# A change to a kernel

A Trainium2 kernel in raw Bass. Each change is traced through the code before it is run; then its result is given, and at the end why.

## The inputs

From the reference program:

~~~python
kernel_name = 'mk_seq_postln_d2_jaxref_r4_7ae0bc'
~~~

The reference program's inputs, by name, type and shape:

~~~text
L0_attn_x: float32 [2, 1024, 512]
L0_attn_cos: float32 [1024, 32]
L0_attn_sin: float32 [1024, 32]
L0_attn_Wq: float32 [512, 512]
L0_attn_Wk: float32 [512, 512]
L0_attn_Wv: float32 [512, 512]
L0_attn_Wo: float32 [512, 512]
L0_ffn_gate_up_packed: int32 [2816, 64]
L0_ffn_gate_up_scales: float16 [4, 2816]
L0_ffn_down_packed: int32 [512, 176]
L0_ffn_down_scales: float16 [11, 512]
L1_attn_Wq: float32 [32, 512]
L1_attn_Wk: float32 [32, 512]
L1_attn_Wog: float32 [512, 512]
L1_attn_Wig: float32 [512, 512]
L1_attn_Wo: float32 [512, 512]
L1_attn_g_norm_w: float32 [512]
L1_ffn_router_weight: float32 [512]
L1_ffn_router_bias: float32 [1]
L1_ffn_w1: float32 [512, 2048]
L1_ffn_b1: float32 [2048]
L1_ffn_w2: float32 [2048, 512]
L1_ffn_b2: float32 [512]
~~~

## The kernel

This version passes the check below. Parts that the changes do not touch are left out, as marked.

~~~python
from contextlib import ExitStack
import concourse.bass as bass
from concourse import mybir
F32 = mybir.dt.float32
F32R = mybir.dt.float32r
F16 = mybir.dt.float16
I32 = mybir.dt.int32
U16 = mybir.dt.uint16
ALU = mybir.AluOpType
ACT = mybir.ActivationFunctionType
AX = mybir.AxisListType
ds = bass.ds
P = 128
NB = 2
T = 1024
C = 512
KC = C // P
BLK = 512
TB = BLK // P
NBLK = NB * T // BLK
# ... lines 21 to 53 left out
class Constants:
    def __init__(self, nc, ctx):
        def sb(name, shape, dt=F32):
            return ctx.enter_context(nc.sbuf_tensor(name, shape, dt))
        self.ident = sb("ident", [P, P])
        self.ones = sb("ones", [P, P])
        self.before = sb("before", [P, P])
# ... lines 61 to 95 left out
class Carried:
    def __init__(self, nc, ctx):
        self.nc = nc
        size = 202 * 1024 + 64
        self.at = aligned(nc.sbuf_base)
        ctx.enter_context(nc.sbuf_tensor("arena", [P, size // 4], F32))
        self.ps = ctx.enter_context(nc.psum_tensor("ps", [P, 8, 512], F32))
        put = self.put
# ... lines 104 to 117 left out
    def put(self, name, shape, at, dt=F32):
        return self.nc.alloc_sbuf_tensor_at(name, shape, dt, offset=self.at + int(at * 1024))
def linear_attention(nc, x_in, xT, wT, gu_packed, gu_scales, dn_packed, dn_scales, dn_parts, carried, const):
    ctx, sems = ExitStack(), []
    ctx.callback(clear_semaphores, nc, sems)
    with ctx:
        def sb(name, shape, dt=F32):
            return ctx.enter_context(nc.sbuf_tensor(name, shape, dt))
        def sem(name):
            sems.append(nc.alloc_semaphore(name))
            return sems[-1]
        put = carried.put
# ... lines 130 to 170 left out
        ps = carried.ps
        KV, SMALL, PROJ, GROUP, ROWS_T = 0, 1, 4, 4, 0
# ... lines 173 to 249 left out
        def _(sp):
# ... lines 251 to 267 left out
            def rows_of(n, tiles, s):
                first, last = TB * n + tiles[0], TB * n + tiles[-1] + 1
# ... lines 270 to 312 left out
        def _(act):
            def x_high(n):
# ... lines 315 to 317 left out
                cols = slice(2 * P, BLK) if n == 0 else slice(0, BLK)
# ... lines 319 to 433 left out
        def _(dve):
# ... lines 435 to 440 left out
            def x_low(n):
                dve.wait_ge(s_xth, n + 1)
                cols = slice(2 * P, BLK) if n == 0 else slice(0, BLK)
# ... lines 444 to 641 left out
        def _(pe):
# ... lines 643 to 646 left out
            def tile_kv(b, n, weights=(WK, WV)):
                i = NT * b + n
                h, t = n // TB, n % TB
                bank = PROJ + 2 * (n % 2)
# ... lines 651 to 805 left out
class FinishRows:
    def __init__(self, nc, x, y, junk, const, sb, sem):
        self.x, self.y, self.junk, self.const = x, y, junk, const
        self.ss = sb("ss", [P, TB])
        self.ms = sb("fms", [P, TB])
# ... lines 811 to 817 left out
        self.s_ss = sem("squares_summed")
        self.s_ms = sem("mean_square_ready")
        self.s_rms = sem("rms_ready")
# ... lines 821 to 830 left out
    def squares(self, act, b, tiles):
        act.wait_ge(self.s_ye, TB * (b + 1))
        act.wait_ge(self.s_ms, b)
        for t in tiles:
            act.wait_ge(self.s_ss, TB * b + t)
            act.activation(self.junk[:, :], self.y[:, t, :], ACT.Square, accum_out=self.ss[:, t:t + 1]).then_inc(self.s_ss, 1)
    def mean_square(self, dve, b):
        dve.wait_ge(self.s_ss, TB * b + TB)
        dve.tensor_scalar(self.ms[:, :], self.ss[:, :], 1.0 / C, RMS_EPS, ALU.mult, ALU.add).then_inc(self.s_ms, 1)
    def inverse_rms(self, pool, b):
        pool.wait_ge(self.s_ms, b + 1)
        pool.tensor_tensor(self.rms[:, :], self.ms[:, :], self.const.minus_half[:, :], ALU.pow).then_inc(self.s_rms, 1)
    def residual(self, dve, b, t):
        if t == 0:
            dve.wait_ge(self.s_rms, b + 1)
        x = self.x[b]
        dve.scalar_tensor_tensor(out=x[:, t, :], in0=self.y[:, t, :], scalar=self.rms[:, t:t + 1], in1=x[:, t, :],
                                 op0=ALU.mult, op1=ALU.add).then_inc(self.s_r, 1)
# ... lines 849 to 854 left out
    def variance(self, dve, b):
# ... lines 856 to 860 left out
        dve.tensor_scalar(self.var[:, :], self.mv[:, :, 1], LN_EPS, None, ALU.add).then_inc(self.s_var, 1)
    def inverse_std(self, pool, b):
        pool.wait_ge(self.s_var, b + 1)
        pool.tensor_tensor(self.rstd[:, :], self.var[:, :], self.const.minus_half[:, :], ALU.pow).then_inc(self.s_rstd, 1)
# ... lines 865 to 871 left out
    def normalise(self, dve, b, t):
# ... lines 873 to 875 left out
        dve.tensor_scalar(x[:, t, :], x[:, t, :], self.mv[:, t, 0:1], self.rstd[:, t:t + 1], ALU.subtract,
                          ALU.mult).then_inc(self.s_out, 1)
# ... lines 878 to 880 left out
GLA_EPS = 1e-5
# ... lines 882 to 885 left out
def feed_forward_to_end(nc, carried, dn_packed, dn_parts, wqkT, wogT, wigT, woT, norm_w, router_w, router_b, x3, score,
# ... lines 887 to 889 left out
    with ctx:
        def sb(name, shape, dt=F32):
            return ctx.enter_context(nc.sbuf_tensor(name, shape, dt))
        def sem(name):
            sems.append(nc.alloc_semaphore(name))
            return sems[-1]
# ... lines 896 to 899 left out
        put = carried.put
# ... lines 901 to 912 left out
        scale_hi = [put(f"scale_hi{i}", [P, C], at_, F16) for i, at_ in enumerate((184, 185, 198, 199))]
# ... lines 914 to 920 left out
        o_hi = put("o_hi", [P, KC, BLK], 132, F32R)
        o_lo = put("o_lo", [P, KC, BLK], 140, F32R)
# ... lines 923 to 926 left out
        k_end = put("k_end", [P, TB, DK], 74)
        pair_t = [put(f"pair_t{i}", [P, 2, P], 150 + i) for i in range(2)]
# ... lines 929 to 935 stand in the diff
        decay = put("decay", [P, 4, TB, DK], 196)
        qx, qs, kx, ks = (put(name, [P, TB, DK], 198 + i / 2) for i, name in enumerate(("qx", "qs", "kx", "ks")))
# ... lines 938 to 944 stand in the diff
        junk_own = put("junk_own", [P, P], 64)
        nw = sb("norm_w_sb", [P, KC])
        q_max = sb("q_max", [P, TB])
# ... lines 948 to 954 stand in the diff
        mv = sb("gmv", [P, TB, 2])
        var = sb("gvar", [P, TB])
# ... lines 957 to 970 left out
        m_raw = [put(f"mw_raw{i}", [P, 2, C], at_) for i, at_ in enumerate((8, 12, 72))]
# ... lines 972 to 977 left out
        h_hi = [put(f"mh_hi{i}", [P, BLK], at_, F32R) for i, at_ in enumerate((188, 190, 102))]
        h_lo = [put(f"mh_lo{i}", [P, BLK], 194 + 2 * i, F32R) for i in range(HS)]
        h = [put(f"mh{i}", [P, BLK], at_) for i, at_ in enumerate((200, 84))]
# ... lines 981 to 998 left out
        ps = carried.ps
        TOK, Y, F, AS, BC, OT = 3, 4, 5, 6, 6, 7
# ... lines 1001 to 1033 left out
        s_at = sem("scores_masked")
        s_su = sem("state_update_done")
        s_s = sem("state_ready")
# ... lines 1037 to 1045 stand in the diff
        s_go = sem("go_done")
        s_sg = sem("gsilu_done")
        s_p = sem("p_ready")
        s_ph = sem("p_hi_done")
        s_pl = sem("p_lo_done")
        s_pll = sem("last_p_lo_done")
        s_y = sem("gy_done")
        s_ms = sem("gmean_square_ready")
        s_rms = sem("grms_ready")
# ... lines 1055 to 1063 left out
        s_sc = sem("scores_kept")
# ... lines 1065 to 1127 left out
        rows = FinishRows(nc, x, y_sb, f_junk, const, sb, sem)
        block = ctx.enter_context(nc.Block())
        LAST = NBLK - 1
# ... lines 1131 to 1145 left out
                return first_tokens[:, :, :]
            return ps[:, token_bank(n), :].rearrange("p (t f) -> p t f", t=TB)[:, :, 0:2 * DK]
        def gate_bank(n, m):
# ... lines 1149 to 1154 stand in the diff
            return 2 + t % 2 if n == LAST else Y
        def x_bank(k, c):
            return FG + c if k <= NBLK + 1 else F
        NPL = NB * NT8 // 2
# ... lines 1159 to 1247 left out
        def _(act):
            def weight_high(i):
                act.wait_ge(s_w[i], 32 if i == WQK else 16)
                act.activation(w_hi[i][:, :, :], w_raw[i][:, :, :], ACT.Copy).then_inc(s_wh, 1)
            def x_high(k, c):
                act.wait_ge(s_tp, KC * (k - 1) + c + 1)
                act.activation(xt_hi[k % 2][:, c, :], ps[:, x_bank(k, c), :], ACT.Copy).then_inc(s_xth, 1)
# ... lines 1255 to 1260 left out
            def first_group(b, j, part):
# ... lines 1262 to 1267 left out
                act.activation(acc[part][u // 2 % 2][:, :], ps[:, FG, :], ACT.Copy, scale=gu_scale[:, part * IT + j, 0:1]).then_inc(s_g0, 1)
# ... lines 1269 to 1274 left out
            def f_high(k):
                act.wait_ge(s_h, k + 1)
                act.wait_ge(s_dn, max(0, k - HS + 1))
                act.activation(f_hi[k % HS][:, :], f_sg[k % 2][:, :], ACT.Copy).then_inc(s_hh, 1)
            def take_qk(n):
                act.wait_ge(s_qk, n + 1)
                act.wait_ge(s_sum, n)
                act.activation(qk_f[:, :], ps[:, qk_bank(n), :], ACT.Copy).then_inc(s_qkf, 1)
            def take_first_tokens():
                act.wait_ge(s_tok, 1)
                act.activation(first_tokens[:, :, :], ps[:, token_bank(0), :].rearrange("p (t f) -> p t f", t=TB)[:, :, 0:2 * DK],
                               ACT.Copy).then_inc(s_tkc, 1)
# ... lines 1287 to 1302 left out
            def take_pairs(n, t):
                i = TB * n + t
                act.wait_ge(s_ftt, i + 1)
                if n:
                    act.wait_ge(s_pl, KC * n - 2)
                if i >= 2:
                    act.wait_ge(s_o, i - 1)
                act.activation(pair_t[t % 2][0:2 * DK, :, :].rearrange("d a n -> d (a n)"), ps[0:2 * DK, feature_bank(n, t), 0:2 * P], ACT.Copy).then_inc(s_pt, 1)
            def take_queries(n, t):
                i = TB * n + t
                act.wait_ge(s_ftt, i + 1)
# ... lines 1314 to 1353 stand in the diff
                act.wait_ge(s_nw, 16)
                act.wait_ge(s_w[WO], 16)
                for c in chunks_of_c:
                    act.activation(w_hi[WO][:, c, :], w_raw[WO][:, c, :], ACT.Copy, scale=nw[:, c:c + 1]).then_inc(s_fold, 1)
            def p_high(n, m):
                act.wait_ge(s_p, KC * n + m + 1)
                act.wait_ge(s_y, TB * n)
                act.activation(p_hi[:, m, :], sg[m][:, :], ACT.Copy).then_inc(s_ph, 1)
            def upper_half(n):
                act.wait_ge(m_w[n % SLOTS], 16 * (n // SLOTS + 1))
                if n < 2:
                    act.wait_ge(s_go, KC * LAST)
                elif n < 8:
                    act.wait_ge(s_go, KC * NBLK)
# ... lines 1368 to 1376 left out
                act.activation(m_hi[n][:, :, :], raw(n), ACT.Copy).then_inc(m_wh, 1)
            def pair_weights(b):
                act.wait_ge(s_sc, 2 * b + 2)
                tiles = slice(NT8 * b, NT8 * (b + 1))
                act.activation(pair[:, tiles, 1], routed[:, tiles], ACT.Sigmoid).then_inc(s_sig, 1)
            def take_scores(b, bank):
                act.wait_ge(s_bc, b + 1)
                act.activation(scores[b][:, :].rearrange("p (a n) -> p a n", a=2), ps[:, bank:bank + 2, :], ACT.Copy).then_inc(s_sb, 1)
            def selected_high(b):
                for c in range(KC):
                    act.wait_ge(m_tp, KC * b + c + 1)
                    act.activation(mxt_hi[:, c, :], ps[:, H + c, :], ACT.Copy).then_inc(m_xth, 1)
            for b in range(NBLK):
                for j in range(IT):
# ... lines 1391 to 1412 left out
                    else:
                        act.activation(late_y[:, :], ps[:, LATE_Y, :], ACT.Copy).then_inc(s_ly, 1)
# ... lines 1415 to 1420 left out
                    if b == LAST and j == SQUARES_LAST:
                        rows.squares(act, b - 1, range(TB))
                    elif 0 < b < LAST and j in (TAKE, TAKE + 1):
                        rows.squares(act, b - 1, range(2 * (j - TAKE), 2 * (j - TAKE) + 2))
# ... lines 1425 to 1431 left out
            rows.take(act, LAST, 0, ps[:, FY, :], s_dn)
            for n in range(NBLK):
                for t in range(TB):
# ... lines 1435 to 1437 left out
                    if n == 0 and t == 0:
                        for u in range(1, TB):
                            rows.take(act, LAST, u, ps[:, FY + u, :], s_dn)
# ... lines 1441 to 1446 left out
                    elif n == 0 and t == 1:
                        rows.squares(act, LAST, range(2, TB))
                    elif n == 0 and t == 2:
                        weight_high(WOG)
                    elif n == 0 and t == 3:
# ... lines 1452 to 1476 stand in the diff
                    softplus(n + 1)
                silu(n, 0)
# ... lines 1479 to 1499 left out
            for b in range(NB):
                if b:
                    selected_high(b)
                for j in range(FT + 1):
                    if j < FT:
# ... lines 1505 to 1511 left out
                        act.activation(h_hi[j % HS][:, :], h[j % 2][:, :], ACT.Copy).then_inc(m_hh, 1)
# ... lines 1513 to 1521 left out
            for t in range(TB - 1):
# ... lines 1523 to 1525 left out
                act.activation(m_shift[:, t:t + 1], m_neg[:, t:t + 1], ACT.Copy, scale=m_rstd[:, t:t + 1]).then_inc(m_sf, 1)
# ... lines 1527 to 1530 left out
        def _(dve):
            def x_low(k, c):
                dve.wait_ge(s_xth, KC * (k - 1) + c + 1)
                dve.tensor_tensor(xt_lo[k % 2][:, c, :], ps[:, x_bank(k, c), :], xt_hi[k % 2][:, c, :].bitcast(F32), ALU.subtract).then_inc(s_xtl, 1)
# ... lines 1535 to 1540 left out
            def late_rows(u):
                r = x[LAST][:, TB - 1, :]
                if u == 12:
                    r = x[LAST][:, TB - 2, :]
                    dve.tensor_scalar(r, r, carried.last_mv[:, 0:1], carried.last_rstd[:, :], ALU.subtract, ALU.mult).then_inc(s_late, 1)
                elif u == 9:
                    dve.wait_ge(s_ly, 1)
                    dve.tensor_tensor(r, late_y[:, :], r, ALU.add).then_inc(s_late, 1)
# ... lines 1549 to 1551 left out
                elif u == 11:
# ... lines 1553 to 1556 left out
                    dve.tensor_scalar(carried.late_var[:, :], carried.late_mv[:, 1:2], LN_EPS, None, ALU.add).then_inc(s_late, 1)
                elif u == 15:
                    dve.wait_ge(s_lrstd, 1)
                    dve.tensor_scalar(r, r, carried.late_mv[:, 0:1], carried.late_rstd[:, :], ALU.subtract, ALU.mult).then_inc(s_late, 1)
# ... lines 1561 to 1565 left out
            def groups(b, j, part):
                u = unit(b, j, part)
                a = acc[part][u // 2 % 2]
                for c in range(1, KC):
# ... lines 1570 to 1574 left out
                    dve.scalar_tensor_tensor(out=a[:, :], in0=ps[:, FG + c, :], scalar=gu_scale[:, part * IT + j, c:c + 1],
                                             in1=a[:, :], op0=ALU.mult, op1=ALU.add).then_inc(s_acc, 1)
            def weight_low(i):
                dve.wait_ge(s_wh, i + 1)
                dve.tensor_tensor(w_lo[i][:, :, :], w_raw[i][:, :, :], w_hi[i][:, :, :].bitcast(F32), ALU.subtract).then_inc(s_wl, 1)
# ... lines 1580 to 1586 left out
            def q_shift(n):
                if n == 0:
                    dve.wait_ge(s_tkc, 1)
                else:
                    dve.wait_ge(s_tok, n + 1)
                dve.tensor_reduce(q_max[:, :], tokens(n)[:, :, 0:DK], AX.X, ALU.max).then_inc(s_qm, 1)
                dve.wait_ge(s_qm, n + 1)
                dve.tensor_tensor(qx[:, :, :], tokens(n)[:, :, 0:DK], q_max[:, :].unsqueeze(2).to_broadcast([P, TB, DK]),
                                  ALU.subtract).then_inc(s_qx, 1)
            def k_plus_one(n):
                dve.wait_ge(s_ke, n + 1)
                dve.tensor_scalar(kx[:, :, :], kx[:, :, :], 1.0, None, ALU.add).then_inc(s_k1, 1)
            def k_inverse(n):
                dve.wait_ge(s_k1, n + 1)
                dve.reciprocal(ks[:, :, :], kx[:, :, :]).then_inc(s_ks, 1)
            def k_sigmoid(n):
                k_plus_one(n)
                k_inverse(n)
            def q_normalise(n):
                dve.wait_ge(s_qe, n + 1)
                dve.tensor_reduce(q_sum[:, :], qx[:, :, :], AX.X, ALU.add).then_inc(s_qn, 1)
# ... lines 1608 to 1610 left out
                dve.tensor_tensor(qs[:, :, :], qx[:, :, :], q_inv[:, :].unsqueeze(2).to_broadcast([P, TB, DK]), ALU.mult).then_inc(s_qn, 1)
# ... lines 1612 to 1617 left out
            def key_pairs(n):
# ... lines 1619 to 1621 left out
                dve.tensor_tensor(k_pair[:, :, 0, :], ks[:, :, :], grow[:, :, :], ALU.mult)
                dve.tensor_tensor(k_pair[:, :, 1, :], ks[:, :, :], decay[:, 1, :, :], ALU.mult)
            def query_pairs(n):
                for a in range(2):
                    half = slice(a * HALF, (a + 1) * HALF)
                    dve.tensor_tensor(q_pair[half, :, a, :], qs[half, :, :], decay[half, 0, :, :], ALU.mult)
            def query_copies(n):
                dve.tensor_tensor(q_state[:, :, :, :], copies(qs[:, :, :]), copies(decay[:, 2, :, :]), ALU.mult)
            def key_copies(n):
                dve.tensor_tensor(k_end[:, :, :], ks[:, :, :], decay[:, 3, :, :], ALU.mult).then_inc(s_ft, 1)
# ... lines 1632 to 1636 left out
            def mask(n, t):
                i = TB * n + t
                dve.wait_ge(s_a, i + 1)
                if i >= 2:
                    dve.wait_ge(s_o, i - 1)
                dve.tensor_tensor(at[t % 2][:, :], ps[:, AS, P:2 * P], const.upto[:, :], ALU.mult).then_inc(s_at, 1)
            def next_state(n, t):
# ... lines 1644 to 1646 left out
                dve.wait_ge(s_o, i)
                if n % 2 == 0 and t == 0:
                    dve.tensor_copy(state[t % 2][:, :], ps[:, AS, 0:P]).then_inc(s_s, 1)
                else:
                    dve.wait_ge(s_s, i)
                    dve.scalar_tensor_tensor(out=state[t % 2][:, :], in0=state[1 - t % 2][:, :], scalar=dec[:, t:t + 1],
                                             in1=ps[:, AS, 0:P], op0=ALU.mult, op1=ALU.add).then_inc(s_s, 1)
# ... lines 1654 to 1665 stand in the diff
                dve.wait_ge(s_of, TB * n + TB)
                dve.tensor_tensor(sg[m][:, :], sg[m][:, :], o_f[:, m, :], ALU.mult).then_inc(s_p, 1)
            def last_p_low(m):
                dve.wait_ge(s_ph, KC * LAST + m + 1)
                dve.tensor_tensor(p_lo[:, m, :], sg[m][:, :], p_hi[:, m, :].bitcast(F32), ALU.subtract).then_inc(s_pll, 1)
            def residual(n, t):
                i = TB * n + t
                if t == 0:
                    dve.wait_ge(s_rms, n + 1)
                dve.wait_ge(s_y, i + 1)
                dve.scalar_tensor_tensor(out=x[n][:, t, :], in0=ps[:, y_bank(n, t), :], scalar=rms[n % 2][:, t:t + 1], in1=x[n][:, t, :],
                                         op0=ALU.mult, op1=ALU.add).then_inc(s_r, 1)
# ... lines 1678 to 1680 left out
            def variance(n):
# ... lines 1682 to 1686 left out
                dve.tensor_scalar(var[:, :], mv[:, :, 1], LN_EPS, None, ALU.add).then_inc(s_var, 1)
            def normalise(n):
                dve.wait_ge(s_rstd, n + 1)
                for t in range(TB):
                    dve.tensor_scalar(x[n][:, t, :], x[n][:, t, :], mv[:, t, 0:1], rstd[:, t:t + 1], ALU.subtract,
                                      ALU.mult).then_inc(s_out, 1)
            def router(n):
                dve.wait_ge(s_out, TB * n + TB)
                dve.wait_ge(s_sc, n)
                if n == 0:
                    dve.wait_ge(s_rw, 32)
                    dve.wait_ge(rows.s_r, TB * NBLK)
                elif n == 2:
                    dve.wait_ge(s_cnt, 3 * NT8 - 1)
                for t in range(TB):
                    dve.wait_ge(s_dot, TB * n + t)
                    dve.tensor_tensor_reduce(out=router_junk[:, :], in0=x[n][:, t, :], in1=rw_sb[:, :], scale=1.0, scalar=0.0,
                                             op0=ALU.mult, op1=ALU.add, accum_out=dot[:, t:t + 1]).then_inc(s_dot, 1)
                dve.wait_ge(s_dot, TB * n + TB)
                dve.tensor_scalar(score[:, TB + TB * n:TB + TB * (n + 1)], dot[:, :], rb_sb[:, 0:1], None, ALU.add).then_inc(s_sc, 1)
            def lower_half(n):
                dve.wait_ge(m_wh, n + 1)
                dve.tensor_tensor(m_lo[n][:, :, :], raw(n), m_hi[n][:, :, :].bitcast(F32), ALU.subtract).then_inc(m_wl, 1)
            def diagonals(b):
                tiles = slice(NT8 * b, NT8 * (b + 1))
                dve.wait_ge(s_sc, 2 * b + 2)
# ... lines 1713 to 1717 left out
                dve.tensor_tensor(diag[b][:, :, :], const.ident[:, :].unsqueeze(1).to_broadcast([P, NT8, P]),
                                  routed[:, tiles].unsqueeze(2).to_broadcast([P, NT8, P]), ALU.mult).then_inc(s_diag, 1)
            def rank(b, t):
# ... lines 1721 to 1730 left out
                for a, (lo, hi, op) in enumerate(todo):
                    dve.tensor_scalar(junk[:, lo:hi], scores[b][:, lo:hi], s_t, None, op, ALU.add,
                                      accum_out=counts[:, len(todo) - 1 - a, t:t + 1]).then_inc(s_cnt, 1)
# ... lines 1734 to 1736 left out
                dve.scalar_tensor_tensor(out=junk_own[:, :], in0=scores[b][:, t * P:(t + 1) * P], scalar=s_t, in1=const.before[:, :],
                                         op0=ALU.is_equal, op1=ALU.mult, accum_out=counts[:, 2, t:t + 1]).then_inc(s_cnt, 1)
                k += 1
                dve.wait_ge(s_cnt, k)
                dve.scalar_tensor_tensor(out=row[b][:, t:t + 1], in0=counts[:, 0, t:t + 1], scalar=counts[:, 1, t:t + 1],
                                         in1=counts[:, 2, t:t + 1], op0=ALU.add, op1=ALU.add).then_inc(s_row, 1)
            def selected_low(b):
                for c in range(KC):
                    dve.wait_ge(m_xth, KC * b + c + 1)
                    dve.tensor_tensor(mxt_lo[:, c, :], ps[:, H + c, :], mxt_hi[:, c, :].bitcast(F32), ALU.subtract).then_inc(m_xtl, 1)
            def plain_statistics(k):
# ... lines 1748 to 1757 left out
                dve.tensor_scalar(p_var[k % 2][:, :], p_mv[k % 2][:, :, 1], LN_EPS / 4, None, ALU.add).then_inc(s_pvar, 1)
# ... lines 1759 to 1772 left out
            def add_outputs(b):
                for t in range(TB):
                    dve.wait_ge(m_yt, TB * b + t + 1)
                    dve.wait_ge(m_b2, 2 * TB * b + TB + t + 1)
                    dve.scalar_tensor_tensor(out=xsel[b][:, t, :], in0=ps[:, MY + t, :], scalar=sel[b][:, t, 1:2], in1=xsel[b][:, t, :],
                                             op0=ALU.mult, op1=ALU.add).then_inc(m_r, 1)
# ... lines 1779 to 1781 left out
            def finish_selected(t):
# ... lines 1783 to 1785 left out
                dve.scalar_tensor_tensor(out=x_, in0=ps[:, MY + t, :], scalar=sel[1][:, t, 1:2], in1=x_, op0=ALU.mult, op1=ALU.add).then_inc(m_r, 1)
# ... lines 1787 to 1794 left out
                dve.tensor_scalar(m_var[:, t:t + 1], m_mv[:, t, 1:2], LN_EPS, None, ALU.add).then_inc(m_vr, 1)
                if t < TB - 1:
                    dve.tensor_scalar(m_neg[:, t:t + 1], m_mv[:, t, 0:1], -1.0, None, ALU.mult).then_inc(m_ng, 1)
            def normalise_selected(t):
                x_ = xsel[1][:, t, :]
                dve.wait_ge(m_rs, t + 2)
                dve.tensor_scalar(x_, x_, m_mv[:, t, 0:1], m_rstd[:, t:t + 1], ALU.subtract, ALU.mult).then_inc(m_out, 1)
            dve.memset(counts[:, 1, :], 0.0).then_inc(s_czero, 1)
            for b in range(NBLK):
                for j in range(IT):
# ... lines 1805 to 1835 left out
                    if b == LAST and j == FRONT_TOK:
                        k_sigmoid(0)
# ... lines 1838 to 1841 left out
                    elif b == LAST and j == FRONT_SUMS + 1:
                        key_copies(0)
                        rows.mean_square(dve, b - 1)
# ... lines 1845 to 1847 left out
            for n in range(NBLK):
                for t in range(TB):
# ... lines 1850 to 1853 left out
                    if n == 0 and t == 0:
                        for i in range(2 * (IT - ROWS_LAST), 3 * TB + 1):
                            rows.step(dve, LAST - 1, i)
                    if n == 0 and t == 3:
                        weight_low(WOG)
                    if n == 1:
                        rows.add_residual(dve, LAST, t)
# ... lines 1861 to 1864 left out
                    if n == 0 and t == 1:
                        rows.mean_square(dve, LAST)
                    if n == LAST:
                        rank(0, 2 + t)
                if n == 1:
                    rows.variance(dve, LAST)
                if n:
                    variance(n - 1)
                else:
                    q_shift(1)
                    k_plus_one(1)
# ... lines 1876 to 1882 stand in the diff
                elif n:
                    softmax_and_sigmoid(n + 1)
# ... lines 1885 to 1888 left out
                    normalise(n - 1)
                if n == 2:
# ... lines 1891 to 1896 stand in the diff
                elif n == LAST:
                    normalise(2)
# ... lines 1899 to 1936 left out
            for b in range(NB):
                first, behind = ((0, PLAIN_0), (PLAIN_0, NPL))[b]
                if b == 0:
                    selected_residual(b)
                for k in range(first, behind + 1):
                    if k < behind:
                        plain_statistics(k)
                    if k > first:
# ... lines 1945 to 1954 left out
            dve.tensor_tensor(h_lo[(FT - 1) % HS][:, :], h[(FT - 1) % 2][:, :], h_hi[(FT - 1) % HS][:, :].bitcast(F32), ALU.subtract).then_inc(m_hl, 1)
# ... lines 1956 to 1960 left out
        def _(pool):
            def join_o(n, t):
                i = TB * n + t
                pool.wait_ge(s_ol, i + 1)
# ... lines 1965 to 1970 stand in the diff
                    pool.wait_ge(s_r, TB * (n - 1))
                pool.tensor_tensor(rms[n % 2][:, :], ms[:, :], const.minus_half[:, :], ALU.pow).then_inc(s_rms, 1)
            def inverse_std(n):
                pool.wait_ge(s_var, n + 1)
                pool.tensor_tensor(rstd[:, :], var[:, :], const.minus_half[:, :], ALU.pow).then_inc(s_rstd, 1)
            def p_low(n, m):
                pool.wait_ge(s_ph, KC * n + m + 1)
                pool.tensor_tensor(p_lo[:, m, :], sg[m][:, :], p_hi[:, m, :].bitcast(F32), ALU.subtract).then_inc(s_pl, 1)
# ... lines 1979 to 1992 left out
            def plain_rstd(k):
                pool.wait_ge(s_pvar, k + 1)
                pool.tensor_tensor(p_rstd[k % 2][:, :], p_var[k % 2][:, :], const.minus_half[:, 0:2], ALU.pow).then_inc(s_prstd, 1)
            def selected_rstd():
                pool.wait_ge(m_vr, 1)
                pool.tensor_tensor(m_rstd[:, :], m_var[:, :], const.minus_half[:, :], ALU.pow).then_inc(m_rs, 1)
# ... lines 1999 to 2029 left out
            def down_weights(j):
# ... lines 2031 to 2034 left out
                pool.tensor_tensor(dn_hi[:, j, :], dn_val[:, j % DN_SLOTS, :], scale_hi[i][:, :], ALU.mult).then_inc(s_dh, 1)
                pool.tensor_tensor(dn_lo[:, j, :], dn_val[:, j % DN_SLOTS, :], scale_lo[i][:, :], ALU.mult).then_inc(s_dl, 1)
            def product(k):
                pool.wait_ge(s_fsg, k + 1)
                pool.wait_ge(s_acc, 3 * (2 * k + 1) + 3)
                pool.tensor_tensor(f_sg[k % 2][:, :], f_sg[k % 2][:, :], acc[1][k % 2][:, :], ALU.mult).then_inc(s_h, 1)
            def f_low(k):
                pool.wait_ge(s_hh, k + 1)
                pool.wait_ge(s_dn, max(0, k - HS + 1))
                pool.tensor_tensor(f_lo[k % HS][:, :], f_sg[k % 2][:, :], f_hi[k % HS][:, :].bitcast(F32), ALU.subtract).then_inc(s_hl, 1)
            for b in range(NBLK):
                for j in range(IT):
# ... lines 2047 to 2049 left out
                    elif j == (ROWS_LAST if b == LAST else ROWS) - 1:
                        rows.inverse_rms(pool, b - 1)
                    f_low(IT * b + j)
                    if b == 0 and j == 5:
                        pool.wait_ge(s_late, 4)
                        pool.tensor_tensor(carried.late_rstd[:, :], carried.late_var[:, :], const.minus_half[:, 0:1], ALU.pow).then_inc(s_lrstd, 1)
                    if b and j == (ROWS_LAST if b == LAST else ROWS) + TB - 1:
                        rows.inverse_std(pool, b - 1)
# ... lines 2058 to 2063 left out
                    pool.wait_ge(s_id, 1)
                pool.wait_ge(s_row, NT8 * b + t + 1)
                scatter_pairs(b, t)
# ... lines 2067 to 2072 stand in the diff
                        for u in range(3):
                            scatter(0, u)
                    elif n == LAST:
                        scatter(0, 2 + t)
                if n == 1:
# ... lines 2078 to 2088 stand in the diff
                    p_low(n, 3)
            pool.wait_ge(s_pr0, 16)
            for t in range(TB):
                gather(0, t)
            inverse_std(LAST)
            for b in range(NB):
                for j in range(FT if b < NB - 1 else FT - 1):
# ... lines 2096 to 2099 left out
                    pool.tensor_tensor(h_lo[j % HS][:, :], h[j % 2][:, :], h_hi[j % HS][:, :].bitcast(F32), ALU.subtract).then_inc(m_hl, 1)
# ... lines 2101 to 2110 left out
        def _(pe):
# ... lines 2112 to 2134 left out
            def down_tiles(k, tiles):
# ... lines 2136 to 2142 left out
                for t in tiles:
                    if k == 0 and t == LATE_Y:
                        pe.wait_ge(s_ly, 1)
                    if j == 0 and b:
                        pe.wait_ge(rows.s_ye, TB * (b - 1) + t + 1)
# ... lines 2148 to 2162 left out
            def transpose_x(k, c):
                if k == NBLK + 1:
                    bank_left(unit(NBLK, 0, 0), c)
                    pe.wait_ge(rows.s_out, TB * 2)
                elif k > NBLK:
# ... lines 2168 to 2170 left out
                    if c == 0:
                        pe.wait_ge(rows.s_out, TB * (k - NBLK + 1))
                for t in range(TB):
                    ins = pe.transpose(ps[:, x_bank(k, c), t * P:(t + 1) * P], x[k % NBLK][:, t, c * P:(c + 1) * P], const.ident[:, :])
                ins.then_inc(s_tp, 1)
            def project_qk(n):
# ... lines 2177 to 2180 left out
                    pe.wait_ge(s_wl, 1)
                    bank_left(unit(LAST, FRONT_QK, 1), 0)
                for c in range(KC):
# ... lines 2184 to 2192 stand in the diff
                    ins = pe.transpose(ps[:, token_bank(n), t * P:(t + 1) * P], qk_f[:, t * P:(t + 1) * P], const.ident[:, :])
                ins.then_inc(s_tok, 1)
            def gate_sums(n):
# ... lines 2196 to 2199 left out
                for a, m in enumerate((const.within, const.to_half, const.upto, const.before)):
                    pe.matmul(ps[:, qk_bank(n), a * P:(a + 1) * P], m[:, :], soft[:, :, 0, :], start=True, stop=True)
                for t in range(TB):
                    ins = pe.matmul(ps[:, token_bank(n), D_COL + t:D_COL + t + 1], soft[:, t, :, :].rearrange("p r d -> p (r d)"),
                                    const.ones[:, 0:1], start=True, stop=True)
                ins.then_inc(s_sum, 1)
            def transpose_features(n, t):
                i = TB * n + t
                pe.wait_ge(s_ft, n + 1)
                pe.wait_ge(s_pt, i)
                pe.wait_ge(s_qt, i)
                if 0 < n < LAST:
                    pe.wait_ge(s_xtl, KC * (NBLK + n) + t)
                if i == 0:
                    pe.wait_ge(s_acc, 3 * unit(NBLK, 0, 0))
                    pe.wait_ge(s_xtl, KC * (NBLK + 1))
                elif i == 1:
                    pe.wait_ge(rows.s_ye, TB * NBLK)
                F = feature_bank(n, t)
                pe.transpose(ps[0:2 * DK, F, 0:P], k_pair[:, t, :, :].rearrange("p a d -> p (a d)"), const.ident[:, :])
                pe.transpose(ps[0:2 * DK, F, P:2 * P], q_pair[:, t, :, :].rearrange("p a d -> p (a d)"), const.ident[:, :])
                pe.transpose(ps[:, F, 2 * P:3 * P], q_state[:, t, :, :].rearrange("p r d -> p (r d)"), const.ident[:, :]).then_inc(s_ftt, 1)
# ... lines 2222 to 2239 left out
                    pe.wait_ge(s_pz, i + 1)
                pe.matmul(ps[:, AS, P:2 * P], pair_t[t % 2][:, 0, :], pair_t[t % 2][:, 1, :], start=True, stop=True).then_inc(s_a, 1)
            def outputs(n, t):
# ... lines 2243 to 2249 stand in the diff
                if i == 0:
                    pe.wait_ge(rows.s_ye, TB * NBLK)
                elif t == 0:
                    pe.wait_ge(s_sg, KC * n)
# ... lines 2254 to 2277 stand in the diff
                    if m == 0:
                        pe.wait_ge(s_wl, 2)
                    if m < 3:
                        pe.wait_ge(rows.s_ye, TB * LAST + m + 1)
                    else:
                        pe.wait_ge(s_s, TB)
                        pe.wait_ge(s_at, TB)
                elif m == 0:
                    pe.wait_ge(s_r, TB * n)
# ... lines 2287 to 2293 stand in the diff
            def gate_o(n, m):
                if m == 0:
                    pe.wait_ge(s_ol, TB * n + TB)
                    pe.wait_ge(s_wl, 3)
                for c in range(KC):
                    ins = three_products(pe, ps[:, gate_bank(n, m), :], w_hi[WOG][:, c, m * P:(m + 1) * P], w_lo[WOG][:, c, m * P:(m + 1) * P],
                                         o_hi[:, c, :], o_lo[:, c, :], False, c == KC - 1)
                ins.then_inc(s_go, 1)
            def project_chunks(n, t, chunks_of_c):
                i = TB * n + t
                for c in chunks_of_c:
                    if t == 0:
                        if n < LAST:
                            pe.wait_ge(s_pl, KC * n + c + 1)
                        elif c < 2:
                            pe.wait_ge(s_pl, KC * LAST + c + 1)
# ... lines 2310 to 2315 left out
            def out_bank_left(n, t):
                i = TB * n + t
                if n == 0 and t == 0:
                    pe.wait_ge(s_wl, 4)
                pe.wait_ge(s_r, max(i - 1, TB * n) if n == LAST else i)
# ... lines 2321 to 2336 stand in the diff
                    for t in range(TB):
                        ins = pe.transpose(ps[:, H + c, t * P:(t + 1) * P], xsel[b][:, t, c * P:(c + 1) * P], const.ident[:, :])
                    ins.then_inc(m_tp, 1)
# ... lines 2340 to 2376 left out
                if j == FT - 1:
                    ins.then_inc(m_yt, 1)
# ... lines 2379 to 2386 stand in the diff
                    ins = pe.matmul(ps[:, bank + a, :], const.ones[:, :], diag[b][:, 4 * a:4 * a + 4, :].rearrange("p a n -> p (a n)"),
                                    start=True, stop=True)
# ... lines 2389 to 2418 left out
            for n in range(NBLK):
                for t in range(TB):
                    if t == 0:
                        transpose_features(n, 0)
                    early = 2 if t == 0 else 0
                    if early and n:
                        out_bank_left(n - 1, 0)
                        project_chunks(n - 1, 0, range(early))
                    update(n, t)
                    if early and n == 0:
                        gate_x(0, 0, range(early))
                    scores(n, t)
                    if 0 < n < LAST:
                        transpose_x(NBLK + n + 1, t)
                    if early and n:
                        transpose_features(n, 1)
                        project_chunks(n - 1, 0, range(early, KC))
                    elif n:
                        project_out(n - 1, t)
                    elif t < 3:
                        gate_x(0, t, range(early, KC))
# ... lines 2440 to 2446 stand in the diff
                if n == 0:
                    gate_x(0, 3, range(2))
                    transpose_qk(1)
                elif n < LAST:
# ... lines 2451 to 2457 stand in the diff
                    transpose_qk(n + 1)
# ... lines 2459 to 2464 stand in the diff
                if n:
                    gate_x(n, 2)
# ... lines 2467 to 2504 left out
def transformer_two_layers(nc, x, xT, wqT, wkT, wvT, woT, gu_packed, gu_scales, dn_packed, dn_scales,
# ... lines 2506 to 2513 left out
    with ExitStack() as ctx:
        const = Constants(nc, ctx)
# ... lines 2516 to 2560 left out
~~~

## The check

Each version is built for the chip and then run in the instruction-level simulator with its race detector on. The run must end, and the outputs must be finite and agree with the reference within bounds. A version can fail by a data race, a semaphore race, a deadlock, NaN or inf, wrong values, a read of memory that it has not written, or a refusal by the build. The simulator fills memory that was never written with NaN and refuses most reads of bytes that still belong to an earlier tile.

## Change 1, to the kernel above

~~~diff
--- before.py
+++ after.py
@@ -929,7 +929,7 @@
         q_rows = [put(f"q_rows{i}", [P, P], 148 + i / 2) for i in range(2)]
         at = [put(f"gat{i}", [P, P], 149 + i / 2) for i in range(2)]
         state = [put(f"state{i}", [P, P], 104 + i / 2) for i in range(2)]
-        o_tok = put("o_tok", [P, C], 184)
+        sq = [put(f"o_squares{i}", [P, KC, P], at_) for i, at_ in enumerate((184, 102))]
         qk_f = put("qk_f", [P, BLK], 194)
         first_tokens = put("first_tokens", [P, TB, 2 * DK], 192)
         soft = put("soft", [P, TB, REP, DK], 194)
@@ -938,7 +938,6 @@
         k_pair = put("k_pair", [P, TB, 2, DK], 200)
         q_pair = put("q_pair", [P, TB, 2, DK], 201)
         sg = [put(f"gsg{i}", [P, BLK], at_) for i, at_ in enumerate((186, 84, 102, 184))]
-        junk_a = sg[0]
         grow = kx
         router_junk = put("router_junk", [P, C], 156)
         rw_sb = put("rw_sb", [P, C], 192)
@@ -948,7 +947,6 @@
         q_sum = sb("q_sum", [P, TB])
         q_inv = sb("q_inv", [P, TB])
         dec = sb("dec", [P, TB])
-        ss = [sb(f"gss{i}", [P, TB]) for i in range(2)]
         ms = sb("ms", [P, TB])
         rms = [sb(f"grms{i}", [P, TB]) for i in range(2)]
         st = sb("gst", [P, TB, 6])
@@ -1037,9 +1035,10 @@
         s_two = sem("two_chunks_done")
         s_pz = sem("pair_rows_zeroed")
         s_o = sem("o_done")
-        s_ot = sem("o_taken")
+        s_sq = sem("o_squared")
+        s_sh = sem("o_squares_by_halves")
+        s_sc = sem("o_squares_over_chunks")
         s_ss = sem("o_squares_summed")
-        s_ott = sem("o_transposed")
         s_oh = sem("o_hi_done")
         s_ol = sem("o_lo_done")
         s_of = sem("o_joined")
@@ -1149,6 +1148,12 @@
             return (0, 1, 2, AS)[m] if n == 0 else (Y, 0, Y, 1)[m]
         def out_at(n, j):
             return (3 + j % 2, slice((j // 2) * P, (j // 2 + 1) * P)) if n == 0 else (j, slice(0, P))
+        def out_chunks(n):
+            if n == 0:
+                return ps[:, 3:5, 0:2 * P].rearrange("p a (h c) -> p h a c", c=P)
+            return ps[:, 0:4, 0:P]
+        def chunks_of_tile(n, tile):
+            return tile.rearrange("p (h a) c -> p h a c", a=2) if n == 0 else tile
         def feature_bank(n, t):
             return OT if n == 0 and t == 0 else F
         def y_bank(n, t):
@@ -1314,40 +1319,25 @@
                 if i >= 2:
                     act.wait_ge(s_o, i - 1)
                 act.activation(q_rows[t % 2][:, :], ps[:, feature_bank(n, t), 2 * P:3 * P], ACT.Copy).then_inc(s_qt, 1)
-            def take_o(n, t):
+            def o_high(n, t):
                 i = TB * n + t
                 act.wait_ge(s_o, i + 1)
-                act.wait_ge(s_ott, i)
-                act.wait_ge(s_ss, i)
-                act.wait_ge(s_pl, KC * n)
-                if n == 0:
-                    chunks_out, chunks_in = "p (h a c) -> p a h c", ps[:, 3:5, 0:2 * P].rearrange("p a (h c) -> p a h c", c=P)
-                    act.activation(o_tok[:, :].rearrange(chunks_out, a=2, c=P), chunks_in, ACT.Copy).then_inc(s_ot, 1)
-                else:
-                    act.activation(o_tok[:, :].rearrange("p (j c) -> p j c", c=P), ps[:, 0:4, 0:P], ACT.Copy).then_inc(s_ot, 1)
+                act.wait_ge(s_go, KC * n)
+                act.wait_ge(s_of, TB * n)
+                act.activation(chunks_of_tile(n, o_hi[:, :, t * P:(t + 1) * P]), out_chunks(n), ACT.Copy).then_inc(s_oh, 1)
             def square_o(n, t):
                 i = TB * n + t
-                act.wait_ge(s_ot, i + 1)
+                act.wait_ge(s_o, i + 1)
+                if i >= 2:
+                    act.wait_ge(s_ss, i - 1)
                 act.wait_ge(s_pl, KC * n)
-                if i == 0:
-                    act.wait_ge(rows.s_ss, TB * NBLK)
-                if n >= 2:
-                    act.wait_ge(s_rms, n - 1)
-                act.activation(junk_a[:, :], o_tok[:, :], ACT.Square, accum_out=ss[n % 2][:, t:t + 1]).then_inc(s_ss, 1)
-            def o_high(n, t):
-                i = TB * n + t
-                act.wait_ge(s_ott, i + 1)
-                act.wait_ge(s_go, KC * n)
-                act.wait_ge(s_of, TB * n)
-                act.activation(o_hi[:, :, t * P:(t + 1) * P], ps[:, OT, :].rearrange("p (m n) -> p m n", m=KC), ACT.Copy).then_inc(s_oh, 1)
+                act.activation(chunks_of_tile(n, sq[t % 2][:, :, :]), out_chunks(n), ACT.Square).then_inc(s_sq, 1)
             def silu(n, m):
                 k = KC * n + m
                 act.wait_ge(s_go, k + 1)
                 if m == 0:
                     act.wait_ge(s_pl, KC * n)
-                    act.wait_ge(s_ss, TB * n + TB)
-                elif m == 3:
-                    act.wait_ge(s_ott, TB * n + TB)
+                elif m >= 2:
                     act.wait_ge(s_ss, TB * n + TB)
                 act.activation(sg[m][:, :], ps[:, gate_bank(n, m), :], ACT.Silu).then_inc(s_sg, 1)
             def fold_norm_w(chunks_of_c):
@@ -1452,25 +1442,17 @@
                         fold_norm_w(range(2))
                     if n == 0 and t == 0:
                         rows.squares(act, LAST, range(2))
-                    if t:
-                        square_o(n, t - 1)
                     if n == 0 and t == 3:
                         take_qk(1)
-                    if t:
-                        o_high(n, t - 1)
                     if t < TB - 1:
                         take_pairs(n, t + 1)
                         take_queries(n, t + 1)
-                    take_o(n, t)
+                    o_high(n, t)
+                    square_o(n, t)
                 if n == 0:
                     exponentials(1)
-                    o_high(0, TB - 1)
                 elif n < LAST:
                     take_qk(n + 1)
-                    o_high(n, TB - 1)
-                else:
-                    o_high(n, TB - 1)
-                square_o(n, TB - 1)
                 if n < LAST:
                     if n:
                         exponentials(n + 1)
@@ -1654,12 +1636,13 @@
             def o_low(n, t):
                 i = TB * n + t
                 dve.wait_ge(s_oh, i + 1)
-                dve.tensor_tensor(o_lo[:, :, t * P:(t + 1) * P], ps[:, OT, :].rearrange("p (m n) -> p m n", m=KC),
-                                  o_hi[:, :, t * P:(t + 1) * P].bitcast(F32), ALU.subtract).then_inc(s_ol, 1)
+                dve.wait_ge(s_sq, i + 1)
+                dve.tensor_tensor(chunks_of_tile(n, o_lo[:, :, t * P:(t + 1) * P]), out_chunks(n),
+                                  chunks_of_tile(n, o_hi[:, :, t * P:(t + 1) * P].bitcast(F32)), ALU.subtract).then_inc(s_ol, 1)
             def mean_square(n):
                 dve.wait_ge(s_ss, TB * n + TB)
                 dve.wait_ge(s_rms, n)
-                dve.tensor_scalar(ms[:, :], ss[n % 2][:, :], 1.0 / C, GLA_EPS, ALU.mult, ALU.add).then_inc(s_ms, 1)
+                dve.tensor_scalar(ms[:, :], ps[:, OT, 0:TB], 1.0 / C, GLA_EPS, ALU.mult, ALU.add).then_inc(s_ms, 1)
             def gated(n, m):
                 k = KC * n + m
                 dve.wait_ge(s_sg, k + 1)
@@ -1876,7 +1859,6 @@
                 o_low(n, TB - 1)
                 if n == 0:
                     k_inverse(1)
-                mean_square(n)
                 if n == LAST:
                     rank(0, 6)
                     rank(0, 7)
@@ -1891,6 +1873,7 @@
                     router(1)
                     diagonals(0)
                 gated(n, 0)
+                mean_square(n)
                 if n == 1:
                     for t in range(TB):
                         rows.normalise(dve, LAST, t)
@@ -1965,6 +1948,13 @@
                 pool.wait_ge(s_p, KC * n)
                 tile = slice(t * P, (t + 1) * P)
                 pool.tensor_tensor(o_f[:, :, tile], o_hi[:, :, tile].bitcast(F32), o_lo[:, :, tile].bitcast(F32), ALU.add).then_inc(s_of, 1)
+            def sum_squares(n, t):
+                i = TB * n + t
+                q = sq[t % 2]
+                pool.wait_ge(s_sq, i + 1)
+                pool.tensor_tensor(q[:, 0:2, :], q[:, 0:2, :], q[:, 2:4, :], ALU.add).then_inc(s_sh, 1)
+                pool.wait_ge(s_sh, i + 1)
+                pool.tensor_tensor(q[:, 0, :], q[:, 0, :], q[:, 1, :], ALU.add).then_inc(s_sc, 1)
             def inverse_rms(n):
                 pool.wait_ge(s_ms, n + 1)
                 if n >= 2:
@@ -2067,6 +2057,7 @@
             for n in range(NBLK):
                 for t in range(TB):
                     join_o(n, t)
+                    sum_squares(n, t)
                     if n == 0 and t == 0:
                         rows.inverse_rms(pool, LAST)
                     if n == LAST and t == 0:
@@ -2078,11 +2069,11 @@
                     rows.inverse_std(pool, LAST)
                 if n:
                     inverse_std(n - 1)
-                inverse_rms(n)
                 if n == LAST:
                     scatter(0, 6)
                     scatter(0, 7)
                 p_low(n, 0)
+                inverse_rms(n)
                 p_low(n, 1)
                 if n < LAST:
                     p_low(n, 2)
@@ -2184,9 +2175,12 @@
                     ins = three_products(pe, ps[:, qk_bank(n), :], w_hi[WQK][:, c, :], w_lo[WQK][:, c, :], xt_hi[n % 2][:, c, :], xt_lo[n % 2][:, c, :],
                                          c == 0, c == KC - 1)
                 ins.then_inc(s_qk, 1)
+            def outputs_left(i):
+                pe.wait_ge(s_ol, i)
+                pe.wait_ge(s_sq, i)
             def transpose_qk(n):
                 pe.wait_ge(s_qkf, n + 1)
-                pe.wait_ge(s_ot, TB * n)
+                outputs_left(TB * n)
                 if n == 0:
                     bank_left(unit(LAST, FRONT_TOK, 1), 1)
                 for t in range(TB):
@@ -2243,7 +2237,7 @@
                 i = TB * n + t
                 first = n % 2 == 0 and t == 0
                 pe.wait_ge(s_at, i + 1)
-                pe.wait_ge(s_ot, i)
+                outputs_left(i)
                 if not first:
                     pe.wait_ge(s_qt, i + 1)
                     pe.wait_ge(s_s, i)
@@ -2254,24 +2248,22 @@
                 for chunks_of_o in ((0, 1), (2, 3)) if n == 0 else (range(KC),):
                     for j in chunks_of_o:
                         bank, cols = out_at(n, j)
-                        ins = pe.matmul(ps[:, bank, cols], at[t % 2][:, :], x[n][:, t, j * P:(j + 1) * P], start=True, stop=first)
+                        ins = pe.matmul(ps[:, bank, cols], x[n][:, t, j * P:(j + 1) * P], at[t % 2][:, :], start=True, stop=first)
                     if not first:
                         if n == 0 and 2 in chunks_of_o:
                             pe.wait_ge(s_two, t)
                         for j in chunks_of_o:
                             bank, cols = out_at(n, j)
                             d = slice(j * DK, (j + 1) * DK)
-                            ins = pe.matmul(ps[:, bank, cols], q_rows[t % 2][d, :], state[1 - t % 2][d, :], start=False, stop=True)
+                            ins = pe.matmul(ps[:, bank, cols], state[1 - t % 2][d, :], q_rows[t % 2][d, :], start=False, stop=True)
                         if n == 0 and 0 in chunks_of_o:
                             ins.then_inc(s_two, 1)
                 ins.then_inc(s_o, 1)
-            def transpose_o(n, t):
+            def total_squares(n, t):
                 i = TB * n + t
-                pe.wait_ge(s_ot, i + 1)
-                pe.wait_ge(s_ol, i)
-                for m in range(KC):
-                    ins = pe.transpose(ps[:, OT, m * P:(m + 1) * P], o_tok[:, m * P:(m + 1) * P], const.ident[:, :])
-                ins.then_inc(s_ott, 1)
+                pe.wait_ge(s_sc, i + 1)
+                pe.wait_ge(s_ms, n)
+                pe.matmul(ps[:, OT, t:t + 1], sq[t % 2][:, 0, :], const.ones[:, 0:1], start=True, stop=True).then_inc(s_ss, 1)
             def gate_x(n, m, chunks_of_c=range(KC)):
                 k = KC * n + m
                 if n == 0:
@@ -2287,7 +2279,7 @@
                 elif m == 2:
                     pe.wait_ge(s_sg, k - 1)
                 else:
-                    pe.wait_ge(s_ot, TB * n + TB)
+                    outputs_left(TB * n + TB)
                 for c in chunks_of_c:
                     three_products(pe, ps[:, gate_bank(n, m), :], w_hi[WIG][:, c, m * P:(m + 1) * P], w_lo[WIG][:, c, m * P:(m + 1) * P],
                                    xt_hi[n % 2][:, c, :], xt_lo[n % 2][:, c, :], c == 0, False)
@@ -2321,16 +2313,16 @@
                 if t == 0 and n < LAST:
                     pe.wait_ge(s_sg, KC * n + 3)
                 elif t == 0:
-                    pe.wait_ge(s_ot, TB * NBLK)
+                    outputs_left(TB * NBLK)
             def project_out(n, t):
                 out_bank_left(n, t)
                 project_chunks(n, t, range(KC))
             def selected_transposes(b):
                 pe.wait_ge(s_sel, 16 * TB * (b + 1))
                 if b == 0:
-                    pe.wait_ge(s_ol, TB * NBLK)
-                    pe.wait_ge(s_ot, TB * NBLK)
+                    outputs_left(TB * NBLK)
                     pe.wait_ge(s_s, TB * NBLK)
+                    pe.wait_ge(s_ms, NBLK)
                 for c in range(KC):
                     if b:
                         pe.wait_ge(m_g, FT * b - KC + c + 1)
@@ -2379,8 +2371,8 @@
             def broadcast_scores(b, bank):
                 pe.wait_ge(s_diag, b + 1)
                 if b == 0:
-                    pe.wait_ge(s_ot, TB * LAST)
-                    pe.wait_ge(s_ol, TB * LAST)
+                    outputs_left(TB * LAST)
+                    pe.wait_ge(s_ms, LAST)
                 else:
                     pe.wait_ge(s_r, TB * NBLK)
                 for a in range(2):
@@ -2440,7 +2432,7 @@
                     else:
                         project_qk(1)
                     if t:
-                        transpose_o(n, t - 1)
+                        total_squares(n, t - 1)
                     if t < TB - 1 and not (early and n):
                         transpose_features(n, t + 1)
                     outputs(n, t)
@@ -2451,7 +2443,6 @@
                     project_qk(n + 1)
                 if n:
                     gate_x(n, 0)
-                transpose_o(n, TB - 1)
                 if n == 0:
                     gate_x(0, 3, range(2, KC))
                 elif n < LAST:
@@ -2459,6 +2450,7 @@
                 if n:
                     gate_x(n, 1)
                 gate_o(n, 0)
+                total_squares(n, TB - 1)
                 gate_o(n, 1)
                 if n < LAST:
                     gate_sums(n + 1)
~~~

### Trace

1. The diff in order.
- Buffers: `o_tok` at 184 becomes `sq`, two `[P, KC, P]` F32 tiles of 2 KiB at 184 and 102. `junk_a` and `ss` go.
- Semaphores: `s_ot` and `s_ott` go. `s_sq`, `s_sh` and `s_sc` come, and `s_ss` stays.
- Views `out_chunks` and `chunks_of_tile`: banks 3 and 4 for n = 0, banks 0 to 3 otherwise.
- ACT: `o_high` and `square_o` both read the output banks directly. `silu` waits on `s_ss` for m = 2 and 3 only.
- DVE: `o_low` reads the output banks. `mean_square` reads `ps[:, OT, 0:TB]` and moves behind `gated(n, 0)`.
- Pool: `sum_squares` after `join_o`. `inverse_rms` moves behind `p_low(n, 0)`.
- PE: `outputs_left`, swapped operands in `outputs`, `total_squares` in place of `transpose_o`, and replaced waits in `gate_x`, `out_bank_left`, `selected_transposes` and `broadcast_scores`.

2. Do the swapped operands still give o? A matmul computes `lhsT.T @ rhs`. With `x[n][:, t, chunk]` stationary and `at` moving, the result is [channel, token]. The second term uses `state[1 - t % 2][d, :]` and `q_rows[t % 2][d, :]`, with K = DK on the same partitions d for both operands, so it is the transpose of the old term. This is the layout that `o_hi[:, m, tile]` held after the old PE transpose. Each group starts with `start=True` and finishes before another group starts in its bank. For n = 0, j = 0, 1 finish in banks 3, 4 before j = 2, 3 start. The `s_two` wait, which keeps the state matmuls of j = 2, 3 behind those of j = 0, 1, is kept. Closed.

3. Does the n = 0 view pair chunks correctly? `out_at(0, j)` gives bank 3 + j % 2 and column block j // 2. `out_chunks` orders as (h, a) with h the column block and a the bank. The tile side splits as `(h a)`, so j = 2h + a. This matches.

4. Can the next tile overwrite an output bank that is still being read? `outputs(n, t)` calls `outputs_left(i)`, which needs `s_ol >= i` and `s_sq >= i`. `square_o` follows `o_high` on ACT, and ScalarE's queue is strict FIFO. DVE's `o_low` waits for `s_oh >= i + 1` and also `s_sq >= i + 1`, so ACT and DVE do not read one bank together, which the Trainium skill's PSUM page names as a collision. Closed by those two waits.

5. Reuse of `sq`. At i = 0, `square_o` waits `s_o >= 1`. At i = 2 it waits `s_ss >= 1`, which means that `total_squares` of tile 0 has read `sq[0]`. In general tile i needs `s_ss >= i - 1`. `sg[2]` and `sg[3]` share 102 and 184: `silu(n, 2)` and `silu(n, 3)` wait `s_ss >= 4n + 4`, and the next `square_o` waits `s_pl >= 4n + 4`. These close if `s_ss` is honest, that is, if `total_squares` really ran after Pool's sums. Who last used 102 before i = 1 stands in omitted lines.

6. Does the move of `mean_square` close a cycle? PE issues `gate_o(n, 0)`, then `total_squares(n, 3)`. ACT's `silu(n, 0)` needs `s_go` and `s_pl >= 4n`. DVE's `gated(n, 0)` needs `s_sg` and `s_of`, then `mean_square` needs `s_ss >= 4n + 4`. Pool's `p_low(n, 0)` needs `s_ph`, whose `p_high` needs `s_p` from `gated(n, 0)`; only then does `inverse_rms` wait on `s_ms`. `sum_squares(n, 3)` is ahead of all that on Pool. No cycle appears here.

7. Bank OT = 7. `feature_bank(0, 0)` is OT. `total_squares(0, 0)` comes on PE at t = 1, after `transpose_features(0, 1)` waited `s_pt >= 1` and `s_qt >= 1`, so ACT has left the bank. For n = 1, t = 0, `total_squares` waits `s_ms >= 1`, so `mean_square(0)` has read the columns. Closed.

8. Within `sum_squares`, the second add reads what the first wrote and waits `s_sh >= i + 1`. Closed. It then does `.then_inc(s_sc, 1)`, and `total_squares` waits `pe.wait_ge(s_sc, i + 1)`. Which semaphore does `s_sc` name? The diff adds `s_sc = sem("o_squares_over_chunks")` next to `s_sq`. Further down the same function body the unchanged text has `s_sc = sem("scores_kept")`. `sem` allocates a new semaphore each time, and the later assignment rebinds the name. Every engine body is defined after both, so every `s_sc` is `scores_kept`. The first semaphore is never incremented or waited on.

9. Who increments `scores_kept` now? Pool does, 16 times, by `sum_squares`. DVE does, once in each `router(n)`: `dve.tensor_scalar(score[...]...).then_inc(s_sc, 1)`. Who waits: PE with i + 1; DVE with `s_sc >= n` in `router` and `2b + 2` in `diagonals`; ACT with `2b + 2` in `pair_weights`.

10. Values by hand. For n = 0, Pool brings it to 1, 2, 3, 4 and PE's waits 1 to 4 are honest, since `router(0)` first needs `s_out >= 4`. A middle trip is n = 2. Pool has given 8 after n = 1 and 11 after tile (2, 2). DVE runs `router(1)` in the tail of n = 2, ahead of `gated(2, 0)`, and `router(0)` is behind it in count. PE's `total_squares(2, 3)` waits for 12. Eleven from Pool plus one from DVE reach 12 without Pool's sum for tile (2, 3).

11. Does something order DVE's increments after Pool's, or after the PE wait? `router` waits on `s_out`, `s_sc`, `s_rw`, `rows.s_r`, `s_cnt` and `s_dot`. DVE's `o_low(2, 3)` waits on `s_oh` and `s_sq`, which ACT raises before Pool sums. The first DVE wait depending on `total_squares(2, 3)` is `mean_square(2)`, and that stands after `router(1)`. So DVE's increment and PE's wait are unordered. On n = 3, PE waits for 13 to 16 while the count already holds up to 12 + 2. `total_squares(3, 0)` waits 13 and is met even if Pool has not started `sum_squares(3, 0)`. PE may then read `sq[0]` before Pool's adds have landed, which is a data race too.

12. The other waiters. `diagonals(0)` needs 2 and sees at least 8; it follows `router(1)` on DVE, but a wait on its own engine's write is now satisfied by Pool's increments. The Trainium skill's VectorE page says that program order does not make a same-engine read after write safe, so that protection has gone as well. `pair_weights(0)` on ACT waits for 2, a value that Pool supplies during n = 0; its call site is left out. No wait hangs, since every count is too high rather than too low.

13. Weighing. Layout, bank hand-over and engine order hold. The certain fault is the name collision: one semaphore takes increments from Pool and DVE, and thresholds of PE, DVE and ACT can be met by either. That is expected to be reported as a semaphore race around n = 2. The early read of `sq`, a data race, comes second; wrong values would come third.

Verdict before the run: it fails with a semaphore race (chance of passing: 3 in 100).

### Result

The version deadlocked.

~~~text
DeadlockException: Deadlock detected!
simulate(): machine quiescent with 11 timeline(s) still parked — deadlock:
  Core 0: DVE waits for PE, PE waits for DVE.
  Core 0: DVE is stuck at I-5631 (TensorReduce, kernel.py:1574): qk_transposed (Sem116) is 1 and must be >= 2. PE I-9315 (Matmult, kernel.py:2187) would add 1, but comes 4 instructions after I-9311, where PE is stuck; 2 more instructions would add to it.
  Core 0: PE is stuck at I-9311 (EventSemaphore, just before kernel.py:2187): o_lo_done (Sem145) is 3 and must be >= 4. DVE I-5638 (TensorTensor, kernel.py:1640) would add 1, but comes 4 instructions after I-5631, where DVE is stuck; 12 more instructions would add to it.
  Core 0: ACT is stuck at I-3990 (Activation, kernel.py:1294): q_shifted (Sem119) is 1 and must be >= 2. DVE I-5633 (TensorTensor, kernel.py:1576) would add 1, but comes 1 instruction after I-5631, where DVE is stuck; 2 more instructions would add to it.
  Core 0: PL is stuck at I-6877 (EventSemaphore, just before kernel.py:1950): o_lo_
~~~

## Trying a fix

No step found this cycle. DVE waits in `q_shift(1)` for `qk_transposed` (`s_tok`) >= 2. PE would raise it in `transpose_qk(1)`, but the new `outputs_left(TB * n)` there waits for `o_lo_done` (`s_ol`) >= 4. Its count is 3, and the fourth increment is DVE's `o_low(0, 3)`, placed behind `q_shift(1)` and `k_plus_one(1)`. ACT's stop on `q_shifted` follows; the PL line is cut. The old wait named ACT's `s_ot`. DVE now reads the output banks itself, and bank 3 is likely the token bank, so the PE wait must stay and `o_low(0, 3)` must go ahead of `q_shift(1)`. ACT already raises `s_oh` and `s_sq` before `exponentials(1)`. The name collision of steps 8 to 11 remains, so the new semaphore needs its own name.

~~~diff
--- before.py
+++ after.py
@@ -1038,5 +1038,5 @@
         s_sq = sem("o_squared")
         s_sh = sem("o_squares_by_halves")
-        s_sc = sem("o_squares_over_chunks")
+        s_sqc = sem("o_squares_over_chunks")
         s_ss = sem("o_squares_summed")
         s_oh = sem("o_hi_done")
@@ -1854,8 +1854,8 @@
                 if n:
                     variance(n - 1)
-                else:
+                o_low(n, TB - 1)
+                if n == 0:
                     q_shift(1)
                     k_plus_one(1)
-                o_low(n, TB - 1)
                 if n == 0:
                     k_inverse(1)
@@ -1955,5 +1955,5 @@
                 pool.tensor_tensor(q[:, 0:2, :], q[:, 0:2, :], q[:, 2:4, :], ALU.add).then_inc(s_sh, 1)
                 pool.wait_ge(s_sh, i + 1)
-                pool.tensor_tensor(q[:, 0, :], q[:, 0, :], q[:, 1, :], ALU.add).then_inc(s_sc, 1)
+                pool.tensor_tensor(q[:, 0, :], q[:, 0, :], q[:, 1, :], ALU.add).then_inc(s_sqc, 1)
             def inverse_rms(n):
                 pool.wait_ge(s_ms, n + 1)
@@ -2262,5 +2262,5 @@
             def total_squares(n, t):
                 i = TB * n + t
-                pe.wait_ge(s_sc, i + 1)
+                pe.wait_ge(s_sqc, i + 1)
                 pe.wait_ge(s_ms, n)
                 pe.matmul(ps[:, OT, t:t + 1], sq[t % 2][:, 0, :], const.ones[:, 0:1], start=True, stop=True).then_inc(s_ss, 1)
~~~

`o_low(0, 3)` needs only `outputs(0, 3)` and ACT's two reads, all issued before `transpose_qk(1)`, so `s_ol` reaches 4 and the cycle opens. For later n the DVE order is unchanged. With its own name, the Pool count is honest and `scores_kept` is DVE's alone again. The remaining risk lies in omitted lines: an earlier reader of address 102, the bank of `broadcast_scores`, or a later wait that the first deadlock hid. Chance of passing: 77 in 100.

The patched version passed the check.

The pass confirms that `o_low(0, 3)` ahead of `q_shift(1)` opens the cycle; the patched version was not run on a chip. This cures the fault and gives up `q_shift(1)` and `k_plus_one(1)` ahead of `o_low(0, 3)`. Bank 3 as token bank was a guess. Of "all issued before `transpose_qk(1)`", ACT's reads are in another queue, ahead of `exponentials(1)`. No run tested the rename alone; the case for it rests on reading the code.

## Why change 1 failed

The deciding rule comes from the code: each engine meets its waits in program order. Before the change, ACT's `take_o(0, 3)` raised `s_ot` without needing DVE's `o_low(0, 3)`. The same waits would hang a chip (not run).

For the shared `s_sc`, an increment that a wait did not count must be ordered after that wait or after the increments it counted. The increment of `router(1)` did not have the first order for PE's wait for 12 in `total_squares(2, 3)`, but it had the second: `normalise(1)`, ahead of it on DVE, waits for `s_rstd >= 2`, which Pool raises in `inverse_std(1)`, behind `sum_squares(2, 3)`.

The trace in hindsight. Step 4 tested `outputs_left` only inside `outputs(n, t)`, and step 6 looked for a cycle only around `mean_square`. No step followed the replaced wait in `transpose_qk`, although step 1 listed `outputs_left`. Step 1's own list of the replaced waits leaves out `transpose_qk`. It was assumed that waiting for DVE's `s_ol` could stand in for waiting for ACT's `s_ot`.

Step 12's "No wait hangs" holds at most for `s_sc`, and step 13's "engine order hold" is false. Step 13 also ranked the wrong event first: the hang comes at n = 0, before `router(0)` runs, so mixed increments of Pool and DVE cannot be met before it.

The double binding of `s_sc`, found in step 8, is a real second fault in the code, though no run reached its mixed increments. The patched version gives the new semaphore its own name.

To carry over. When a wait is moved from one engine's semaphore to another's, go to every call site, including those outside the main loop body. Check that the engine now waited for does not, ahead of its increment, wait, directly or through another engine, on what the waiting engine has yet to issue.
